# Graph edge-message layer: layer norm, gathered tables, one-hot aggregation, residual

A Trainium2 kernel in raw Bass, and a series of changes to it. Each change is traced through the code, then its result is given.

The kernel normalises the rows of `x` in chunks of 7 blocks and multiplies them by parts of `w1` to build `table_a` and `table_b` in DRAM. It then walks the edges in groups of 512, adds the edge product and the table rows, applies ReLU and sums the messages into `aggr` through one-hot matmuls, and ends with a layer norm and a residual. Each engine runs its own queue, with `Fori` loops and a branch on `crooked`: the `If` path uses 64-column windows and the `Else` path scans all of `aggr`. In the opening, the vector queue computes `mean`, variance and scale, the pool queue subtracts the mean, the tensor queue transposes and multiplies, and the scalar queue takes square roots and copies out of PSUM. Hand-counted semaphores such as `s_mean`, `s_centred`, `s_turned`, `s_h_cols`, `s_tab` and `s_plan` order the reuse of SBUF buffers and PSUM banks between queues.

## The inputs

The reference program's inputs, by name, type and shape:

~~~text
x: float32 [12500, 128]
src: int32 [200000]
dst: int32 [200000]
edge_attr_128: float32 [200000, 128]
L0_gnn_W1: float32 [384, 128]
L0_gnn_b1: float32 [128]
L0_gnn_ln_gamma: float32 [128]
L0_gnn_ln_beta: float32 [128]
~~~

## The kernel

This version passes the check below. Parts that the changes do not touch are left out, as marked.

~~~python
from contextlib import ExitStack
import concourse.bass as bass
from concourse import mybir
F32 = mybir.dt.float32
I32 = mybir.dt.int32
ALU = mybir.AluOpType
ACT = mybir.ActivationFunctionType
AX = mybir.AxisListType
P = 128
H = 128
EPS = 1e-5
SUB = 4
GROUP = P * SUB
UNROLL = 4
WIN = 64
LEAD = 128
X_LEAD = 3
AHEAD = 5
WIDE = 512
CHUNK = 7
def past(value, n):
    return not isinstance(value, int) or value >= n
def build(nc, x, src, dst, edge_attr, w1, b1, gamma, beta, out):
    N, E = x.shape[0], edge_attr.shape[0]
    BLOCKS = -(-N // P)
    LAST_ROWS = N - (BLOCKS - 1) * P
    FULL_GROUPS = E // GROUP
    GROUPS = -(-E // GROUP)
    ROUNDS = -(-GROUPS // UNROLL)
    TAIL_START = E - GROUP
    TAIL_DONE = (FULL_GROUPS * GROUP - TAIL_START) // SUB
    QUADS = 4
    ROWS = -(-GROUPS // QUADS)
    ID_ROWS = QUADS * ROWS
    PER_GROUP = P // UNROLL
    CHUNKS = BLOCKS // CHUNK
    ALL_BLOCKS = ROUNDS - 1 + AHEAD
    WIDES = -(-(BLOCKS * P) // WIDE)
    ID_LOADS = 2 + ROWS - (FULL_GROUPS - (QUADS - 1) * ROWS)
    LEFT = GROUPS - (ROUNDS - 1) * UNROLL
# ... lines 41 to 44 left out
    table_a = nc.dram_tensor("table_a", (BLOCKS * P, H), F32)
    table_b = nc.dram_tensor("table_b", (ALL_BLOCKS * P, H), F32)
    ctx = ExitStack()
    with ctx:
        def sb(name, shape, dt=F32):
            return ctx.enter_context(nc.sbuf_tensor(name, shape, dt))
        def bank(name):
            return ctx.enter_context(nc.psum_tensor(name, [P, 512], F32))
        def sem(name):
            return ctx.enter_context(nc.semaphore(name))
# ... lines 55 to 69 left out
        w_c = sb("w_c", [P, H])
        b1_all = sb("b1_all", [P, H])
        gamma_all = sb("gamma_all", [P, H])
        beta_all = sb("beta_all", [P, H])
        flag = sb("flag", [1, 1], I32)
        centred = sb("centred", [P, 2, CHUNK, H])
        mean = sb("mean", [P, CHUNK])
        h_cols = sb("h_cols", [P, 2, CHUNK, P])
        a_out = sb("a_out", [P, 2, CHUNK, H])
        b_first = sb("b_first", [P, AHEAD, H])
        halves = sb("halves", [P, CHUNK, 6])
        pair_sum = sb("pair_sum", [P, CHUNK, 2])
        pair_gap = sb("pair_gap", [P, CHUNK])
# ... lines 83 to 116 left out
        ps_sum = bank("ps_sum")
        ps_fin = bank("ps_fin")
        ps_sums = [ps_sum[:, 0:WIN], ps_fin[:, P:P + WIN]]
        ps_total, ps_hb, ps_b = ps_fin[:, 0:P], ps_fin[:, 2 * P:3 * P], ps_fin[:, 3 * P:4 * P]
        ps_turn = [[ps_edge[0], ps_edge[1]], [ps_hot[0], ps_hot[1]]]
        ps_tab = [[ps_pre[0], ps_pre[1]], [ps_sum, ps_fin]]
        ps_ids = [[ps_pre[0], ps_pre[1], ps_sum, ps_fin], [ps_edge[0], ps_edge[1], ps_hot[0], ps_hot[1]]]
        s_weights = sem("s_weights")
        s_ids = [sem("s_ids_src"), sem("s_ids_dst")]
        s_x = [sem("s_x0"), sem("s_x1")]
        s_pad = sem("s_pad")
        s_const = sem("s_const")
        s_cast = [sem("s_cast_src"), sem("s_cast_dst")]
# ... lines 130 to 197 left out
        def node_rows(tensor, c):
            return tensor[bass.ds(c * (CHUNK * P), CHUNK * P), :].rearrange("(b p) f -> p b f", p=P)
        def group_rows(start):
            return edge_attr[bass.ds(start, GROUP), :].rearrange("(p k) f -> p (k f)", p=P)
        def start_of(i, u):
            if isinstance(i, int) and i * UNROLL + u >= FULL_GROUPS:
                return TAIL_START
            return i * (UNROLL * GROUP) + u * GROUP
        def x_block(b):
            return x_all[:, bass.ds(b, 1), :].rearrange("p o f -> p (o f)")
        def before(i, u):
            return (i, u - 1) if u else (i - 1, UNROLL - 1)
        def after(i, u, n):
            return (i, u + n) if u + n < UNROLL else (i + 1, u + n - UNROLL)
        @block.sync
        def _(sp):
            def load_x(c, par):
                if not isinstance(c, int) or c < CHUNKS - 1:
                    sp.dma_start(x_all[:, bass.ds(c * CHUNK, CHUNK), :], node_rows(x, c)).then_inc(s_x[par], 16)
                else:
                    first = (CHUNKS - 1) * CHUNK
                    sp.dma_start(x_all[:, first:BLOCKS - 1, :],
                                 x[first * P:(BLOCKS - 1) * P, :].rearrange("(b p) f -> p b f", p=P)
                                 ).then_inc(s_x[par], 16)
                    sp.wait_ge(s_pad, 1)
                    sp.dma_start(x_all[0:LAST_ROWS, BLOCKS - 1, :], x[(BLOCKS - 1) * P:N, :]
                                 ).then_inc(s_x[par], 16)
            def load_ids(a, ids):
                full = FULL_GROUPS - (QUADS - 1) * ROWS
                sp.dma_start(ids_i[0:ROWS, a, 0:QUADS - 1, :],
                             ids[0:(QUADS - 1) * ROWS * GROUP].rearrange("(q r e) -> r q e", q=QUADS - 1, r=ROWS)
                             ).then_inc(s_ids[a], 16)
                sp.dma_start(ids_i[0:full, a, QUADS - 1, :],
                             ids[(QUADS - 1) * ROWS * GROUP:FULL_GROUPS * GROUP].rearrange("(r e) -> r e", r=full)
                             ).then_inc(s_ids[a], 16)
                for r in range(full, ROWS):
                    sp.dma_start(ids_i[r:r + 1, a, QUADS - 1, :],
                                 ids[TAIL_START:E].rearrange("(r e) -> r e", r=1)).then_inc(s_ids[a], 16)
            load_x(0, 0)
            load_ids(1, dst)
            load_x(1, 1)
            load_ids(0, src)
            sp.dma_start(w_a[:, :], w1[0:H, :]).then_inc(s_weights, 16)
            sp.dma_start(w_b[:, :], w1[H:2 * H, :]).then_inc(s_weights, 16)
            sp.dma_start(w_c[:, :], w1[2 * H:3 * H, :]).then_inc(s_weights, 16)
            for tile, row in ((b1_all, b1), (gamma_all, gamma), (beta_all, beta)):
                sp.dma_start(tile[:, :], row.rearrange("(o f) -> o f", o=1).to_broadcast([P, H])
                             ).then_inc(s_weights, 16)
            def next_x(pair, par):
                sp.wait_ge(s_x[par], pair * 16)
                load_x(pair * 2 + par, par)
            def store_a(pair, par):
                for kept in s_a_kept:
                    sp.wait_ge(kept, pair * 2 + par + 1)
                sp.dma_start(node_rows(table_a, pair * 2 + par), a_out[:, par, :, :]).then_inc(s_a_stored[par], 16)
# ... lines 253 to 267 left out
            with sp.If(crooked < 1):
                def step(i, u):
                    g = i * UNROLL + u
                    if past(i, 1):
                        sp.wait_ge(s_edge_turned, g - UNROLL + 1)
                    sp.dma_start(edges[:, u, :], group_rows(start_of(i, u))).then_inc(s_edges[u], 16)
                    if past(i, 1):
                        sp.wait_ge(s_pre, g - UNROLL + 1)
                    if u == 0:
                        sp.wait_ge(s_b_stored, 16 if isinstance(i, int) and i < 2 else (i - 1) * 16)
                    base = sp.value_load(base_i[0:1, bass.ds(g, 1)], min_val=0, max_val=N - 1)
                    sp.dma_start(b_win[0:WIN, u, :], table_b[bass.ds(base, WIN), :]).then_inc(s_b_win[u], 16)
                sp.wait_ge(s_zero, 1)
                for i in range(3):
# ... lines 282 to 296 left out
            with sp.Else():
                def load(g, start):
                    sp.wait_ge(g_turned, g)
                    sp.dma_start(edges[:, 0, :], group_rows(start)).then_inc(g_edges, 16)
# ... lines 301 to 303 left out
                with sp.Fori(0, BLOCKS - 1) as b:
                    sp.wait_ge(s_out, b + 1)
                    sp.dma_start(out[bass.ds(b * P, P), :], out_rows[:, :]).then_inc(s_out_stored, 16)
                sp.wait_ge(s_out, BLOCKS)
                sp.dma_start(out[(BLOCKS - 1) * P:N, :], out_rows[0:LAST_ROWS, :]).then_inc(s_out_stored, 16)
                sp.wait_ge(s_out_stored, BLOCKS * 16)
        @block.gpsimd
        def _(pool):
            pool.memset(ident[:, :], 0.0).then_inc(s_const, 1)
            pool.memset(ones[:, :], 1.0).then_inc(s_const, 1)
            pool.iota(even[:, :], pattern=[[ROWS * PER_GROUP, QUADS]], base=0, channel_multiplier=PER_GROUP,
                      allow_small_or_imprecise_dtypes=True).then_inc(s_const, 1)
            pool.memset(eps[:, :], EPS).then_inc(s_const, 1)
            pool.wait_ge(s_const, 4)
            pool.affine_select(out=ident[:, :], in_=ident[:, :], compare_op=ALU.not_equal, fill=1.0,
                               base=0, pattern=[[-1, P]], channel_multiplier=1).then_inc(s_const, 1)
            pool.memset(x_all[:, BLOCKS - 1:ALL_BLOCKS, :], 0.0).then_inc(s_pad, 1)
            pool.iota(count[:, :], pattern=[[1, WIDE]], base=0, channel_multiplier=0,
                      allow_small_or_imprecise_dtypes=True)
# ... lines 323 to 326 left out
            pool.memset(onehot[:, :, :, :], 0.0).then_inc(s_zero, 1)
            def chunk(c, par):
                pool.wait_ge(s_mean, c + 1)
                if past(c, 2):
                    pool.wait_ge(s_turned, c - 1)
                pool.tensor_tensor(centred[:, par, :, :], x_all[:, bass.ds(c * CHUNK, CHUNK), :],
                                   mean[:, :].unsqueeze(2).to_broadcast([P, CHUNK, H]), ALU.subtract
                                   ).then_inc(s_centred, 1)
            chunk(0, 0)
            chunk(1, 1)
            with pool.Fori(1, CHUNKS // 2) as pair:
                for par in range(2):
                    chunk(pair * 2 + par, par)
            pool.wait_ge(s_planned, 3)
            crooked = pool.value_load(flag[0:1, 0:1], min_val=0, max_val=ID_ROWS)
            for par in range(2):
                pool.wait_ge(s_a_stored[par], (CHUNKS // 2) * 16)
            with pool.If(crooked < 1):
                def step(i, u):
                    pool.wait_ge(s_picks, i * UNROLL + u + 1)
                    if past(i, 1):
                        pool.wait_ge(s_z, (i - 1) * UNROLL + u + 1)
                    pool.sem_inc(s_gate_pool, 1)
                    for k in range(SUB):
                        pool.indirect_dma_start(
                            a_rows[:, u, k, :], None, table_a[:, :],
                            bass.IndirectOffsetOnAxis(ap=picks[:, u, k:k + 1], axis=0),
                        ).then_inc(s_a_rows[u][k], 16)
                for u in range(UNROLL):
                    step(0, u)
                with pool.Fori(1, ROUNDS - 1) as i:
                    for u in range(UNROLL):
                        step(i, u)
                for u in range(LEFT):
                    step(ROUNDS - 1, u)
            with pool.Else():
                pool.wait_ge(s_b_stored, (BLOCKS - AHEAD + 1) * 16)
                with pool.Fori(0, GROUPS) as g:
                    pool.wait_ge(g_picks, (g + 1) * 2)
                    pool.wait_ge(g_z2, g)
                    pool.sem_inc(s_gate_pool, 1)
                    for k in range(SUB):
                        pool.indirect_dma_start(
# ... lines 370 to 376 left out
        @block.tensor
        def _(pe):
            pe.wait_ge(s_const, 5)
            def turn_ids(a):
                pe.wait_ge(s_cast[a], 1)
                for q in range(QUADS):
                    for k in range(SUB):
                        mm = pe.transpose(ps_ids[a][q][:, k * ROWS:(k + 1) * ROWS],
                                          ids_f[0:ROWS, a, q, k::SUB], ident[0:ROWS, 0:ROWS])
                    mm.then_inc(s_ids_turned, 1)
            turn_ids(1)
            turn_ids(0)
            pe.wait_ge(s_diag, 2)
            pe.wait_ge(s_ids_kept, 2 * QUADS)
            for q in range(QUADS):
                pe.matmul(ps_sum[:, q * ROWS:(q + 1) * ROWS], ones[0:ROWS, :], diagonal[0:ROWS, q, 0:ROWS],
                          start=True, stop=True)
            for q in range(QUADS):
                mm = pe.matmul(ps_fin[0:1, 0:1], bad[0:ROWS, q:q + 1], ones[0:ROWS, 0:1],
                               start=(q == 0), stop=(q == QUADS - 1))
            mm.then_inc(s_plan, 1)
            pe.wait_ge(s_weights, 96)
            def turn_chunk(c, par):
                pe.wait_ge(s_centred, c + 1)
                if past(c, 2):
                    pe.wait_ge(s_h_cols, c - 1)
                for k in range(CHUNK):
                    mm = pe.transpose(ps_turn[par][k // 4][:, (k % 4) * P:(k % 4 + 1) * P],
                                      centred[:, par, k, :], ident[:, :])
                mm.then_inc(s_turned, 1)
            def table_chunk(c, par):
                pe.wait_ge(s_h_cols, c + 1)
                if past(c, 2):
                    for kept in s_a_kept:
                        pe.wait_ge(kept, c - 1)
                for k in range(CHUNK):
                    mm = pe.matmul(ps_tab[par][k // 4][:, (k % 4) * H:(k % 4 + 1) * H],
                                   h_cols[:, par, k, :], w_a[:, :], start=True, stop=True)
                mm.then_inc(s_tab, 1)
            turn_chunk(0, 0)
            turn_chunk(1, 1)
            table_chunk(0, 0)
            pe.wait_ge(s_plan_kept, 1)
            for k in range(AHEAD):
                mm = pe.matmul(ps_tab[1][k // 4][:, (k % 4) * H:(k % 4 + 1) * H],
                               h_cols[:, 0, k, :], w_b[:, :], start=True, stop=True)
            mm.then_inc(s_b_first, 1)
            pe.wait_ge(s_b_first_kept, 1)
            with pe.Fori(1, CHUNKS // 2) as pair:
# ... lines 426 to 430 left out
            crooked = pe.value_load(flag[0:1, 0:1], min_val=0, max_val=ID_ROWS)
            pe.wait_ge(s_h_cols, CHUNKS)
            for kept in s_a_kept:
                pe.wait_ge(kept, CHUNKS)
            def turn_total(b):
                pe.wait_ge(s_staged, b + 1)
                if past(b, 1):
                    pe.wait_ge(s_total, b)
                pe.transpose(ps_total, staged[:, :], ident[:, :]).then_inc(s_fin_turned, 1)
            def turn_hb(j):
                pe.wait_ge(s_hb, j + 1)
                if past(j, 1):
                    pe.wait_ge(s_b_kept, j)
                pe.transpose(ps_hb, hb_rows[:, :], ident[:, :]).then_inc(s_hb_turned, 1)
            def table_b_block(j):
                pe.wait_ge(s_hb_cols, j + 1)
                pe.matmul(ps_b, hb_cols[:, :], w_b[:, :], start=True, stop=True).then_inc(s_b_tab, 1)
            with pe.If(crooked < 1):
                def turn(i, u):
# ... lines 450 to 476 left out
                def sums(i, u):
                    g = i * UNROLL + u
                    pe.wait_ge(s_msg, g + 1)
                    if past(g, 2):
                        pe.wait_ge(s_added, g - 1)
                    for k in range(SUB):
                        mm = pe.matmul(ps_sums[u % 2], msg[:, u % 2, k, :], onehot[:, u, k, 0:WIN],
                                       start=(k == 0), stop=(k == SUB - 1))
                    mm.then_inc(s_sum, 1)
                def round_(i, groups=UNROLL):
                    last = groups < UNROLL
# ... lines 488 to 509 left out
                    round_(i)
                round_(ROUNDS - 1, LEFT)
                sums(ROUNDS - 1, LEFT - 1)
                for b in (BLOCKS - 2, BLOCKS - 1):
                    turn_total(b)
            with pe.Else():
                with pe.Fori(0, BLOCKS - AHEAD) as j:
                    pe.wait_ge(s_b_kept, j)
                    turn_hb(j)
                    table_b_block(j)
                with pe.Fori(0, GROUPS) as g:
                    pe.wait_ge(g_edges, (g + 1) * 16)
                    for k in range(SUB):
                        mm = pe.transpose(ps_edge[0][:, k * P:(k + 1) * P],
                                          edges[:, 0, k * H:(k + 1) * H], ident[:, :])
                    mm.then_inc(g_turned, 1)
                    pe.wait_ge(g_cols, g + 1)
                    pe.wait_ge(g_z, g)
                    for k in range(SUB):
                        mm = pe.matmul(ps_pre[0][:, k * H:(k + 1) * H], edge_cols[:, 0, k * P:(k + 1) * P],
                                       w_c[:, :], start=True, stop=True)
                    mm.then_inc(g_pre, 1)
                    with pe.Fori(0, WIDES) as w:
                        pe.wait_ge(g_msg, g + 1)
                        pe.wait_ge(g_hot, g * WIDES + w + 1)
                        pe.wait_ge(g_added, g * WIDES + w)
                        for k in range(SUB):
                            mm = pe.matmul(ps_sum[:, :], msg[:, 0, k, :], onehot[:, k, :, :],
                                           start=(k == 0), stop=(k == SUB - 1))
                        mm.then_inc(g_sum, 1)
                with pe.Fori(0, BLOCKS) as b:
                    turn_total(b)
        @block.scalar
        def _(act):
            act.wait_ge(s_const, 5)
            def deviate_chunk(c):
                act.wait_ge(s_var, c + 1)
                if past(c, 1):
                    act.wait_ge(s_scale, c)
                act.activation(deviation[:, :], four_var[:, :], ACT.Sqrt, bias=eps[:, 0:1], scale=0.25
                               ).then_inc(s_dev, 1)
            def h_columns(c, par):
                act.wait_ge(s_turned, c + 1)
                if past(c, 2):
                    act.wait_ge(s_tab, c - 1)
                act.activation(h_cols[:, par, 0:4, :].rearrange("p b n -> p (b n)"), ps_turn[par][0][:, :], ACT.Relu)
                act.activation(h_cols[:, par, 4:CHUNK, :].rearrange("p b n -> p (b n)"),
                               ps_turn[par][1][:, 0:(CHUNK - 4) * P], ACT.Relu).then_inc(s_h_cols, 1)
            def keep_a(c, par, half):
                act.wait_ge(s_tab, c + 1)
                if past(half, 1):
                    act.wait_ge(s_a_stored[par], half * 16)
                act.wait_ge(s_scale, c + 1)
                for k in range(4, CHUNK):
                    ins = act.activation(a_out[:, par, k, :], ps_tab[par][1][:, (k - 4) * H:(k - 3) * H],
                                         ACT.Copy, scale=scale_all[:, bass.ds(c * CHUNK + k, 1)])
                ins.then_inc(s_a_kept[1], 1)
            deviate_chunk(0)
            for a, ids, at in ((1, dst_f, 0), (0, src_f, QUADS)):
                if a == 0:
                    act.wait_ge(s_ids[0], ID_LOADS * 16)
                    act.activation(ids_f[0:ROWS, 0, :, :], ids_i[0:ROWS, 0, :, :], ACT.Copy).then_inc(s_cast[0], 1)
                for q in range(QUADS):
                    act.wait_ge(s_ids_turned, at + q + 1)
                    act.activation(ids[:, q * ROWS:(q + 1) * ROWS, :].rearrange("p r k -> p k r"),
                                   ps_ids[a][q][:, 0:SUB * ROWS].rearrange("p (k r) -> p k r", k=SUB),
                                   ACT.Copy).then_inc(s_ids_kept, 1)
            deviate_chunk(1)
            h_columns(0, 0)
            deviate_chunk(2)
            h_columns(1, 1)
            keep_a(0, 0, 0)
            act.wait_ge(s_b_first_kept, 2)
            act.dma_start(table_b[0:AHEAD * P, :].rearrange("(b p) f -> p b f", p=P), b_first[:, :, :]
                          ).then_inc(s_b_stored, 16)
            with act.Fori(1, CHUNKS // 2 - 1) as pair:
                for par in range(2):
                    c = pair * 2 + par
# ... lines 588 to 593 left out
            keep_a(c - 1, 1, CHUNKS // 2 - 2)
            h_columns(c + 1, 1)
            keep_a(c, 0, CHUNKS // 2 - 1)
            keep_a(c + 1, 1, CHUNKS // 2 - 1)
            act.wait_ge(s_planned, 3)
            crooked = act.value_load(flag[0:1, 0:1], min_val=0, max_val=ID_ROWS)
            def h_of(rows, b):
                return act.activation(rows, x_block(b), ACT.Relu, bias=shift_all[:, bass.ds(b, 1)],
                                      scale=scale_all[:, bass.ds(b, 1)])
            def stage(b):
                if past(b, 1):
                    act.wait_ge(s_fin_turned, b)
                    act.wait_ge(s_total, b)
                act.activation(staged[:, :], aggr[:, bass.ds(b * P, P)], ACT.Copy).then_inc(s_staged, 1)
                h_of(h_again[:, :], b).then_inc(s_h_again, 1)
            def deviate(b):
                act.wait_ge(s_o_var, b + 1)
                if past(b, 1):
                    act.wait_ge(s_o_vec, b * 5)
                act.activation(o_dev[:, :], o_moments[:, 1:2], ACT.Sqrt, bias=eps[:, 0:1]).then_inc(s_o_dev, 1)
            def h_ahead(j):
                if past(j, 1):
                    act.wait_ge(s_hb_turned, j)
                h_of(hb_rows[:, :], j + AHEAD).then_inc(s_hb, 1)
            def store_b(j):
                act.wait_ge(s_b_kept, j + 1)
                act.dma_start(table_b[bass.ds((j + AHEAD) * P, P), :], b_rows[:, :]).then_inc(s_b_stored, 16)
            with act.If(crooked < 1):
                def columns(i, u):
                    g = i * UNROLL + u
                    act.wait_ge(s_edge_turned, g + 1)
                    if past(g, 2):
                        act.wait_ge(s_pre, g - 1)
                    act.activation(edge_cols[:, u % 2, :], ps_edge[u % 2][:, :], ACT.Copy).then_inc(s_edge_cols, 1)
                    act.wait_ge(s_hot_turned, g + 1)
                    act.activation(onehot_cols[:, u % 2, :], ps_hot[u % 2][:, :], ACT.Copy).then_inc(s_hot_cols, 1)
                def relu(i, u):
                    act.wait_ge(s_z, i * UNROLL + u + 1)
                    act.activation(msg[:, u % 2, :, :], msg[:, u % 2, :, :], ACT.Relu).then_inc(s_msg, 1)
# ... lines 633 to 654 left out
                deviate(ROUNDS - 3)
                act.wait_ge(s_added, GROUPS)
                for b in (BLOCKS - 2, BLOCKS - 1):
                    stage(b)
                    deviate(b)
            with act.Else():
                with act.Fori(0, BLOCKS - AHEAD) as j:
                    h_ahead(j)
                    store_b(j)
                with act.Fori(0, GROUPS) as g:
                    act.wait_ge(g_turned, g + 1)
                    act.activation(edge_cols[:, 0, :], ps_edge[0][:, :], ACT.Copy).then_inc(g_cols, 1)
                    act.wait_ge(g_z2, g + 1)
                    act.activation(msg[:, 0, :, :], msg[:, 0, :, :], ACT.Relu).then_inc(g_msg, 1)
# ... lines 669 to 673 left out
        def _(dve):
            def statistics(c, par, half):
                loads = 1 if not isinstance(c, int) or c < CHUNKS - 1 else 2
                dve.wait_ge(s_x[par], (half + loads) * 16)
                for k in range(CHUNK):
                    ins = dve.bn_stats(halves[:, k, :], x_block(c * CHUNK + k))
                ins.then_inc(s_vec, 1)
                dve.wait_ge(s_vec, c * 3 + 1)
                if past(c, 1):
                    dve.wait_ge(s_centred, c)
                dve.tensor_tensor(pair_gap[:, :], halves[:, :, 1], halves[:, :, 4], ALU.subtract)
                dve.tensor_tensor(pair_sum[:, :, :], halves[:, :, 1:3], halves[:, :, 4:6], ALU.add).then_inc(s_vec, 1)
                dve.wait_ge(s_vec, c * 3 + 2)
                dve.tensor_scalar(mean[:, :], pair_sum[:, :, 0], 0.5, None, ALU.mult).then_inc(s_mean, 1)
                dve.tensor_tensor(gap_sq[:, :], pair_gap[:, :], pair_gap[:, :], ALU.mult).then_inc(s_vec, 1)
                dve.wait_ge(s_vec, c * 3 + 3)
                if past(c, 1):
                    dve.wait_ge(s_dev, c)
                dve.scalar_tensor_tensor(out=four_var[:, :], in0=pair_sum[:, :, 1], scalar=4.0 / H,
                                         in1=gap_sq[:, :], op0=ALU.mult, op1=ALU.add).then_inc(s_var, 1)
            def scale_and_shift(c):
                at = bass.ds(c * CHUNK, CHUNK)
                dve.wait_ge(s_dev, c + 1)
                dve.reciprocal(scale_all[:, at], deviation[:, :]).then_inc(s_scale, 1)
                dve.wait_ge(s_scale, c + 1)
                dve.scalar_tensor_tensor(out=shift_all[:, at], in0=mean[:, :], scalar=-1.0,
                                         in1=scale_all[:, at], op0=ALU.mult, op1=ALU.mult).then_inc(s_norm, 1)
            def keep_a(c, par, half):
                dve.wait_ge(s_tab, c + 1)
                if past(half, 1):
                    dve.wait_ge(s_a_stored[par], half * 16)
                dve.tensor_tensor(a_out[:, par, 0:4, :], ps_tab[par][0][:, :].rearrange("p (b f) -> p b f", b=4),
                                  scale_all[:, bass.ds(c * CHUNK, 4)].unsqueeze(2).to_broadcast([P, 4, H]), ALU.mult
                                  ).then_inc(s_a_kept[0], 1)
            statistics(0, 0, 0)
            dve.wait_ge(s_ids[1], ID_LOADS * 16)
            dve.tensor_copy(ids_f[0:ROWS, 1, :, :], ids_i[0:ROWS, 1, :, :]).then_inc(s_cast[1], 1)
            scale_and_shift(0)
            dve.wait_ge(s_cast[1], 1)
            dve.tensor_reduce(lowest[0:ROWS, :], ids_f[0:ROWS, 1, :, :], AX.X, ALU.min).then_inc(s_range, 1)
            dve.tensor_reduce(highest[0:ROWS, :], ids_f[0:ROWS, 1, :, :], AX.X, ALU.max).then_inc(s_range, 1)
            statistics(1, 1, 0)
            dve.wait_ge(s_range, 2)
            dve.wait_ge(s_const, 5)
            for q in range(QUADS):
                ins = dve.tensor_scalar(diagonal[0:ROWS, q, 0:ROWS], ident[0:ROWS, 0:ROWS], lowest[0:ROWS, q:q + 1],
                                        None, ALU.mult)
            ins.then_inc(s_diag, 1)
            dve.tensor_tensor(highest[0:ROWS, :], highest[0:ROWS, :], lowest[0:ROWS, :], ALU.subtract
                              ).then_inc(s_range, 1)
# ... lines 724 to 726 left out
            dve.tensor_scalar(highest[0:ROWS, :], highest[0:ROWS, :], float(WIN), None, ALU.is_ge
                              ).then_inc(s_range, 1)
            dve.tensor_tensor(even[0:ROWS, :], even[0:ROWS, :], even[0:ROWS, :], ALU.mult).then_inc(s_range, 1)
            dve.wait_ge(s_range, 6)
            dve.scalar_tensor_tensor(out=bad[0:ROWS, :], in0=even[0:ROWS, :], scalar=float(LEAD * LEAD),
                                     in1=highest[0:ROWS, :], op0=ALU.is_gt, op1=ALU.max).then_inc(s_diag, 1)
            scale_and_shift(1)
            statistics(2, 0, 1)
            scale_and_shift(2)
            keep_a(0, 0, 0)
            dve.wait_ge(s_plan, 1)
            dve.tensor_copy(base_i[:, :], ps_sum[0:1, 0:ID_ROWS]).then_inc(s_planned, 1)
            dve.tensor_copy(flag[:, :], ps_fin[0:1, 0:1]).then_inc(s_planned, 1)
            dve.tensor_copy(base_all[:, :], ps_sum[:, 0:ID_ROWS]).then_inc(s_plan_kept, 1)
            dve.wait_ge(s_ids_kept, QUADS)
            dve.memset(dst_f[0:TAIL_DONE, FULL_GROUPS, :], -1.0).then_inc(s_planned, 1)
            dve.wait_ge(s_b_first, 1)
            dve.wait_ge(s_weights, 96)
            for m, nb in enumerate((4, AHEAD - 4)):
                ins = dve.tensor_tensor(b_first[:, 4 * m:4 * m + nb, :],
                                        ps_tab[1][m][:, 0:nb * H].rearrange("p (b f) -> p b f", b=nb),
                                        scale_all[:, 4 * m:4 * m + nb].unsqueeze(2).to_broadcast([P, nb, H]), ALU.mult)
            ins.then_inc(s_b_first_kept, 1)
            dve.wait_ge(s_b_first_kept, 1)
            dve.tensor_tensor(b_first[:, :, :], b_first[:, :, :],
                              b1_all[:, :].unsqueeze(1).to_broadcast([P, AHEAD, H]), ALU.add).then_inc(s_b_first_kept, 1)
            with dve.Fori(1, CHUNKS // 2 - 1) as pair:
                for par in range(2):
                    c = pair * 2 + par
                    statistics(c + 1, 1 - par, pair + par)
                    scale_and_shift(c + 1)
                    keep_a(c - 1, 1 - par, pair - 1 + par)
            statistics(CHUNKS - 1, 1, CHUNKS // 2 - 1)
            scale_and_shift(CHUNKS - 1)
            for c in range(CHUNKS - 3, CHUNKS):
                keep_a(c, c % 2, c // 2)
            dve.wait_ge(s_planned, 3)
            crooked = dve.value_load(flag[0:1, 0:1], min_val=0, max_val=ID_ROWS)
            dve.wait_ge(s_zero, 1)
            dve.wait_ge(s_ids_kept, 2 * QUADS)
            def hb_columns(j):
                dve.wait_ge(s_hb_turned, j + 1)
                if past(j, 1):
                    dve.wait_ge(s_b_tab, j)
                dve.tensor_copy(hb_cols[:, :], ps_hb).then_inc(s_hb_cols, 1)
            def keep_b(j):
                dve.wait_ge(s_b_tab, j + 1)
                dve.wait_ge(s_b_stored, (j + 1) * 16)
                dve.tensor_tensor(b_rows[:, :], ps_b, b1_all[:, :], ALU.add).then_inc(s_b_kept, 1)
            def add_h(b):
                dve.wait_ge(s_fin_turned, b + 1)
                dve.wait_ge(s_h_again, b + 1)
                if past(b, 1):
                    dve.wait_ge(s_o_vec, b * 5)
                dve.tensor_tensor(total[:, :], ps_total, h_again[:, :], ALU.add).then_inc(s_total, 1)
                dve.wait_ge(s_total, b + 1)
                dve.bn_stats(o_halves[:, :], total[:, :]).then_inc(s_o_vec, 1)
                dve.wait_ge(s_o_vec, b * 5 + 1)
                dve.sem_inc(s_gate_dve, 1)
                dve.bn_aggr(o_moments[:, :], o_halves[:, :]).then_inc(s_o_var, 1)
            def finish(b):
                dve.wait_ge(s_o_dev, b + 1)
                dve.reciprocal(o_scale[:, :], o_dev[:, :]).then_inc(s_o_vec, 1)
                if past(b, 1):
                    dve.wait_ge(s_out_stored, b * 16)
                dve.wait_ge(s_o_vec, b * 5 + 2)
                dve.tensor_scalar(out_rows[:, :], total[:, :], o_moments[:, 0:1], o_scale[:, 0:1],
                                  ALU.subtract, ALU.mult).then_inc(s_o_vec, 1)
                dve.wait_ge(s_o_vec, b * 5 + 3)
                dve.tensor_tensor(out_rows[:, :], out_rows[:, :], gamma_all[:, :], ALU.mult).then_inc(s_o_vec, 1)
                dve.wait_ge(s_o_vec, b * 5 + 4)
                dve.tensor_tensor(out_rows[:, :], out_rows[:, :], beta_all[:, :], ALU.add).then_inc(s_o_vec, 1)
                dve.wait_ge(s_o_vec, b * 5 + 5)
                dve.tensor_tensor(out_rows[:, :], out_rows[:, :], x_block(b), ALU.add).then_inc(s_out, 1)
            with dve.If(crooked < 1):
                def pick(i, u):
                    dve.tensor_copy(picks[:, u, :], src_f[:, bass.ds(i * UNROLL + u, 1), :].rearrange("p o k -> p (o k)")
                                    ).then_inc(s_picks, 1)
                def one_hot(i, u):
                    if past(i, 1):
                        dve.wait_ge(s_sum, (i - 1) * UNROLL + u + 1)
                    dve.tensor_tensor(
                        onehot[:, u, :, 0:WIN],
                        dst_f[:, bass.ds(i * UNROLL + u, 1), :].rearrange("p o k -> p (o k)").unsqueeze(2)
                        .to_broadcast([P, SUB, WIN]),
                        count[:, 0:WIN].unsqueeze(1).to_broadcast([P, SUB, WIN]),
                        ALU.is_equal).then_inc(s_hot, 1)
                def add_a(i, u):
                    g = i * UNROLL + u
                    dve.wait_ge(s_pre, g + 1)
                    for k in range(SUB):
                        dve.wait_ge(s_a_rows[u][k], (i + 1) * 16)
                    if past(g, 2):
                        dve.wait_ge(s_sum, g - 1)
                    dve.tensor_tensor(msg[:, u % 2, :, :].rearrange("p k f -> p (k f)"), ps_pre[u % 2][:, :],
                                      a_rows[:, u, :, :].rearrange("p k f -> p (k f)"), ALU.add).then_inc(s_z, 1)
                def add_sums(i, u):
                    g = i * UNROLL + u
                    base = dve.value_load(base_i[0:1, bass.ds(g, 1)], min_val=0, max_val=N - 1)
                    dve.wait_ge(s_sum, g + 1)
                    if past(g, 1):
                        dve.wait_ge(s_added, g)
                    at = aggr[:, bass.ds(base, WIN)]
                    dve.tensor_tensor(at, ps_sums[u % 2], at, ALU.add).then_inc(s_added, 1)
                def clear(j):
                    dve.tensor_copy(aggr[:, bass.ds((j + AHEAD) * P, P)], zeros[:, :])
# ... lines 833 to 854 left out
                dve.tensor_tensor(dst_f[:, :, :], dst_f[:, :, :],
                                  base_all[:, :].unsqueeze(2).to_broadcast([P, ID_ROWS, SUB]),
                                  ALU.subtract).then_inc(s_rel, 1)
                dve.memset(aggr[:, 0:AHEAD * P], 0.0)
                dve.wait_ge(s_rel, 1)
# ... lines 860 to 867 left out
                add_sums(ROUNDS - 1, LEFT - 1)
                for b in (BLOCKS - 2, BLOCKS - 1):
                    add_h(b)
                    finish(b)
            with dve.Else():
                dve.memset(aggr[:, :], 0.0)
                with dve.Fori(0, BLOCKS - AHEAD) as j:
                    hb_columns(j)
                    keep_b(j)
                with dve.Fori(0, GROUPS) as g:
                    senders = src_f[:, bass.ds(g, 1), :].rearrange("p o k -> p (o k)")
                    receivers = dst_f[:, bass.ds(g, 1), :].rearrange("p o k -> p (o k)")
                    for k in range(2 * SUB):
                        dve.wait_ge(g_rows[k], g * 16)
                    dve.tensor_copy(picks[:, 0, :], senders).then_inc(g_picks, 1)
                    dve.tensor_scalar(picks[:, 1, :], receivers, 0.0, None, ALU.max).then_inc(g_picks, 1)
                    dve.wait_ge(g_pre, g + 1)
                    for k in range(2 * SUB):
# ... lines 886 to 893 left out
                    with dve.Fori(0, WIDES) as w:
# ... lines 895 to 900 left out
                        dve.wait_ge(g_hot, g * WIDES + w + 1)
                        dve.tensor_scalar(receivers, receivers, -float(WIDE), None, ALU.add).then_inc(g_rel, 1)
                        dve.wait_ge(g_sum, g * WIDES + w + 1)
                        at = aggr[:, bass.ds(w * WIDE, WIDE)]
                        dve.tensor_tensor(at, ps_sum[:, :], at, ALU.add).then_inc(g_added, 1)
                with dve.Fori(0, BLOCKS) as b:
                    add_h(b)
                    finish(b)
_INS = ["x", "src", "dst", "edge_attr_128", "L0_gnn_W1", "L0_gnn_b1", "L0_gnn_ln_gamma", "L0_gnn_ln_beta"]
def kernel(**inputs):
# ... lines 911 to 916 left out
    for name in _INS:
        a = _np.ascontiguousarray(inputs[name])
        arrays[f"in_{name}"] = a
        args.append(nc.dram_tensor(f"in_{name}", a.shape, _mybir.dt.from_np(a.dtype), kind="ExternalInput").ap())
    shape = inputs["x"].shape
    args.append(nc.dram_tensor("out_0", shape, _mybir.dt.float32, kind="ExternalOutput").ap())
# ... lines 923 to 926 left out
~~~

## The check

Each version is built for the chip and then run in the instruction-level simulator with its race detector on. The run must end, and the outputs must be finite and agree with the reference within bounds. A version can fail by a data race (a PSUM bank conflict among them), a semaphore race, a deadlock, NaN or inf, wrong values, a read of memory that it has not written, or a refusal by the build. The simulator fills memory that was never written with NaN and refuses most reads of bytes that still belong to an earlier tile.

## Change 1, to the kernel above

~~~diff
--- before.py
+++ after.py
@@ -564,21 +564,26 @@
                     ins = act.activation(a_out[:, par, k, :], ps_tab[par][1][:, (k - 4) * H:(k - 3) * H],
                                          ACT.Copy, scale=scale_all[:, bass.ds(c * CHUNK + k, 1)])
                 ins.then_inc(s_a_kept[1], 1)
-            deviate_chunk(0)
-            for a, ids, at in ((1, dst_f, 0), (0, src_f, QUADS)):
-                if a == 0:
-                    act.wait_ge(s_ids[0], ID_LOADS * 16)
-                    act.activation(ids_f[0:ROWS, 0, :, :], ids_i[0:ROWS, 0, :, :], ACT.Copy).then_inc(s_cast[0], 1)
+            def cast_ids(a):
+                act.wait_ge(s_ids[a], ID_LOADS * 16)
+                act.activation(ids_f[0:ROWS, a, :, :], ids_i[0:ROWS, a, :, :], ACT.Copy).then_inc(s_cast[a], 1)
+            def keep_ids(a, ids, at):
                 for q in range(QUADS):
                     act.wait_ge(s_ids_turned, at + q + 1)
                     act.activation(ids[:, q * ROWS:(q + 1) * ROWS, :].rearrange("p r k -> p k r"),
                                    ps_ids[a][q][:, 0:SUB * ROWS].rearrange("p (k r) -> p k r", k=SUB),
                                    ACT.Copy).then_inc(s_ids_kept, 1)
+            act.activation(o_dev[:, :], eps[:, :], ACT.Sqrt)
+            cast_ids(1)
+            deviate_chunk(0)
+            keep_ids(1, dst_f, 0)
+            cast_ids(0)
+            h_columns(0, 0)
+            keep_ids(0, src_f, QUADS)
             deviate_chunk(1)
-            h_columns(0, 0)
+            keep_a(0, 0, 0)
             deviate_chunk(2)
             h_columns(1, 1)
-            keep_a(0, 0, 0)
             act.wait_ge(s_b_first_kept, 2)
             act.dma_start(table_b[0:AHEAD * P, :].rearrange("(b p) f -> p b f", p=P), b_first[:, :, :]
                           ).then_inc(s_b_stored, 16)
~~~

The change gives the scalar queue `cast_ids` and `keep_ids`, adds a Sqrt into `o_dev`, and moves `h_columns(0, 0)` ahead of `keep_ids(0, src_f, QUADS)` and `keep_a(0, 0, 0)` ahead of `deviate_chunk(2)`. Two things are to be checked: whether every write of `ids_f[0:ROWS, 1]` and every increment of `s_cast[1]` is ordered, and whether `s_turned` can reach 1 before `s_ids_kept` reaches `2 * QUADS`.

`cast_ids(1)` writes `ids_f[0:ROWS, 1, :, :]` on the scalar queue, and the vector queue keeps `dve.tensor_copy(ids_f[0:ROWS, 1, :, :], ids_i[0:ROWS, 1, :, :]).then_inc(s_cast[1], 1)`. Before its write the scalar queue has waited for `s_const`, raised by the pool queue, and `s_ids[1]`, raised by DMAs. The vector queue has waited for `s_x[0]`, its own `s_vec` and `s_ids[1]`. Neither waits for anything the other raises, so two engines write the same bytes unordered. Both convert the same integers, so on a chip this pair alone would leave the same ids; the race rule is broken all the same.

`h_columns(0, 0)` waits for `s_turned` at 1, from `turn_chunk(0, 0)`, which the tensor queue issues behind `pe.wait_ge(s_ids_kept, 2 * QUADS)`, a count of 8. `keep_ids(1, dst_f, 0)` gives 4. The other 4 come from `keep_ids(0, src_f, QUADS)`, queued behind `h_columns(0, 0)`. That circle is a second fault and would hang a chip. The race is met first, because neither cast needs anything from that circle, while a deadlock shows once every queue has parked.

Verdict: it fails with a data race.

Result: the version failed with a data race.

~~~text
RaceCondition: Single-core race (core 0)
WRITE(aggr) without proper synchronization with prior op WRITE(aggr) which is DVE instruction #13, but this WRITE is only synchronized with DVE instructions through #0.
Prior Instruction I-2346 : DVE TensorCopy wait:S[s_ids_dst]>=64 out=[dt.float32@aggr_set+11008:[[13056, 98], [1, 2048]]] in=[dt.int32@aggr_set+6912:[[13056, 98], [1, 2048]]]  update:S[s_cast_dst]++1
Current Instruction I-1831 : ACT Activation wait:S[s_ids_dst]>=64 out=[dt.float32@aggr_set+11008:[[13056, 98], [1, 2048]]] in=[dt.int32@aggr_set+6912:[[13056, 98], [1, 2048]], 0, 1, 0] func=ActivationFunctionType.Copy  update:S[s_cast_dst]++1
~~~

## Change 2, to the kernel above

~~~diff
--- before.py
+++ after.py
@@ -73,7 +73,7 @@
         beta_all = sb("beta_all", [P, H])
         flag = sb("flag", [1, 1], I32)
         centred = sb("centred", [P, 2, CHUNK, H])
-        mean = sb("mean", [P, CHUNK])
+        mean_all = sb("mean_all", [P, BLOCKS])
         h_cols = sb("h_cols", [P, 2, CHUNK, P])
         a_out = sb("a_out", [P, 2, CHUNK, H])
         b_first = sb("b_first", [P, AHEAD, H])
@@ -330,7 +330,8 @@
                 if past(c, 2):
                     pool.wait_ge(s_turned, c - 1)
                 pool.tensor_tensor(centred[:, par, :, :], x_all[:, bass.ds(c * CHUNK, CHUNK), :],
-                                   mean[:, :].unsqueeze(2).to_broadcast([P, CHUNK, H]), ALU.subtract
+                                   mean_all[:, bass.ds(c * CHUNK, CHUNK)].unsqueeze(2).to_broadcast([P, CHUNK, H]),
+                                   ALU.subtract
                                    ).then_inc(s_centred, 1)
             chunk(0, 0)
             chunk(1, 1)
@@ -597,6 +598,7 @@
             keep_a(c + 1, 1, CHUNKS // 2 - 1)
             act.wait_ge(s_planned, 3)
             crooked = act.value_load(flag[0:1, 0:1], min_val=0, max_val=ID_ROWS)
+            act.wait_ge(s_norm, 1)
             def h_of(rows, b):
                 return act.activation(rows, x_block(b), ACT.Relu, bias=shift_all[:, bass.ds(b, 1)],
                                       scale=scale_all[:, bass.ds(b, 1)])
@@ -679,26 +681,21 @@
                     ins = dve.bn_stats(halves[:, k, :], x_block(c * CHUNK + k))
                 ins.then_inc(s_vec, 1)
                 dve.wait_ge(s_vec, c * 3 + 1)
-                if past(c, 1):
-                    dve.wait_ge(s_centred, c)
                 dve.tensor_tensor(pair_gap[:, :], halves[:, :, 1], halves[:, :, 4], ALU.subtract)
                 dve.tensor_tensor(pair_sum[:, :, :], halves[:, :, 1:3], halves[:, :, 4:6], ALU.add).then_inc(s_vec, 1)
                 dve.wait_ge(s_vec, c * 3 + 2)
-                dve.tensor_scalar(mean[:, :], pair_sum[:, :, 0], 0.5, None, ALU.mult).then_inc(s_mean, 1)
+                dve.tensor_scalar(mean_all[:, bass.ds(c * CHUNK, CHUNK)], pair_sum[:, :, 0], 0.5, None, ALU.mult).then_inc(s_mean, 1)
                 dve.tensor_tensor(gap_sq[:, :], pair_gap[:, :], pair_gap[:, :], ALU.mult).then_inc(s_vec, 1)
                 dve.wait_ge(s_vec, c * 3 + 3)
                 if past(c, 1):
                     dve.wait_ge(s_dev, c)
                 dve.scalar_tensor_tensor(out=four_var[:, :], in0=pair_sum[:, :, 1], scalar=4.0 / H,
                                          in1=gap_sq[:, :], op0=ALU.mult, op1=ALU.add).then_inc(s_var, 1)
-            def scale_and_shift(c):
-                at = bass.ds(c * CHUNK, CHUNK)
+            def scale(c):
                 dve.wait_ge(s_dev, c + 1)
-                dve.reciprocal(scale_all[:, at], deviation[:, :]).then_inc(s_scale, 1)
+                dve.reciprocal(scale_all[:, bass.ds(c * CHUNK, CHUNK)], deviation[:, :]).then_inc(s_scale, 1)
+            def keep_a(c, par, half):
                 dve.wait_ge(s_scale, c + 1)
-                dve.scalar_tensor_tensor(out=shift_all[:, at], in0=mean[:, :], scalar=-1.0,
-                                         in1=scale_all[:, at], op0=ALU.mult, op1=ALU.mult).then_inc(s_norm, 1)
-            def keep_a(c, par, half):
                 dve.wait_ge(s_tab, c + 1)
                 if past(half, 1):
                     dve.wait_ge(s_a_stored[par], half * 16)
@@ -708,7 +705,7 @@
             statistics(0, 0, 0)
             dve.wait_ge(s_ids[1], ID_LOADS * 16)
             dve.tensor_copy(ids_f[0:ROWS, 1, :, :], ids_i[0:ROWS, 1, :, :]).then_inc(s_cast[1], 1)
-            scale_and_shift(0)
+            scale(0)
             dve.wait_ge(s_cast[1], 1)
             dve.tensor_reduce(lowest[0:ROWS, :], ids_f[0:ROWS, 1, :, :], AX.X, ALU.min).then_inc(s_range, 1)
             dve.tensor_reduce(highest[0:ROWS, :], ids_f[0:ROWS, 1, :, :], AX.X, ALU.max).then_inc(s_range, 1)
@@ -730,9 +727,9 @@
             dve.wait_ge(s_range, 6)
             dve.scalar_tensor_tensor(out=bad[0:ROWS, :], in0=even[0:ROWS, :], scalar=float(LEAD * LEAD),
                                      in1=highest[0:ROWS, :], op0=ALU.is_gt, op1=ALU.max).then_inc(s_diag, 1)
-            scale_and_shift(1)
+            scale(1)
             statistics(2, 0, 1)
-            scale_and_shift(2)
+            scale(2)
             keep_a(0, 0, 0)
             dve.wait_ge(s_plan, 1)
             dve.tensor_copy(base_i[:, :], ps_sum[0:1, 0:ID_ROWS]).then_inc(s_planned, 1)
@@ -741,6 +738,7 @@
             dve.wait_ge(s_ids_kept, QUADS)
             dve.memset(dst_f[0:TAIL_DONE, FULL_GROUPS, :], -1.0).then_inc(s_planned, 1)
             dve.wait_ge(s_b_first, 1)
+            dve.wait_ge(s_scale, 1)
             dve.wait_ge(s_weights, 96)
             for m, nb in enumerate((4, AHEAD - 4)):
                 ins = dve.tensor_tensor(b_first[:, 4 * m:4 * m + nb, :],
@@ -754,12 +752,14 @@
                 for par in range(2):
                     c = pair * 2 + par
                     statistics(c + 1, 1 - par, pair + par)
-                    scale_and_shift(c + 1)
                     keep_a(c - 1, 1 - par, pair - 1 + par)
+                    scale(c + 1)
             statistics(CHUNKS - 1, 1, CHUNKS // 2 - 1)
-            scale_and_shift(CHUNKS - 1)
+            scale(CHUNKS - 1)
             for c in range(CHUNKS - 3, CHUNKS):
                 keep_a(c, c % 2, c // 2)
+            dve.scalar_tensor_tensor(out=shift_all[:, 0:BLOCKS], in0=mean_all[:, :], scalar=-1.0,
+                                     in1=scale_all[:, 0:BLOCKS], op0=ALU.mult, op1=ALU.mult).then_inc(s_norm, 1)
             dve.wait_ge(s_planned, 3)
             crooked = dve.value_load(flag[0:1, 0:1], min_val=0, max_val=ID_ROWS)
             dve.wait_ge(s_zero, 1)
~~~

The change keeps every chunk's mean in `mean_all`, drops the wait on `s_centred`, splits `scale` from the shift, and computes `shift_all` in one instruction after the last `keep_a`. Two things are to be checked: whether no `mean_all` slice is rewritten while the pool queue's `chunk` may read it, and whether that one increment of `s_norm` orders `shift_all` before every `h_of`.

`statistics` for chunk `c` writes 7 columns, `mean_all[:, bass.ds(c * CHUNK, CHUNK)]`. It is called for 0, 1 and 2 in the opening, for 3 to `CHUNKS - 2` as `c + 1` in the `Fori`, and once for `CHUNKS - 1`. Every slice therefore has one write, and `chunk` reads slice `c` behind `pool.wait_ge(s_mean, c + 1)`. The pool instruction reads nothing else that `statistics` writes, so the removed wait guarded only the shared `mean`, which is gone.

The write of `shift_all[:, 0:BLOCKS]` stands behind the last `keep_a`, which waits for `s_scale` at `CHUNKS`: every reciprocal is done. It also waits for `s_tab` at `CHUNKS`, a count that runs back through `s_h_cols`, `s_turned` and `s_centred` to `s_mean` at `CHUNKS`: every mean is stored. `act.wait_ge(s_norm, 1)` stands ahead of `def h_of`, hence ahead of the calls in `stage` and `h_ahead`, and the one increment satisfies it. The scalar queue's `h_columns` and `keep_a`, which feed `s_tab` and `s_a_stored`, precede that wait, so no circle forms.

Verdict: it passes the check.

Result: the version passed the check.

## Change 3, to the kernel above

~~~diff
--- before.py
+++ after.py
@@ -597,6 +597,7 @@
             keep_a(c + 1, 1, CHUNKS // 2 - 1)
             act.wait_ge(s_planned, 3)
             crooked = act.value_load(flag[0:1, 0:1], min_val=0, max_val=ID_ROWS)
+            act.wait_ge(s_norm, 1)
             def h_of(rows, b):
                 return act.activation(rows, x_block(b), ACT.Relu, bias=shift_all[:, bass.ds(b, 1)],
                                       scale=scale_all[:, bass.ds(b, 1)])
@@ -658,7 +659,7 @@
                     stage(b)
                     deviate(b)
             with act.Else():
-                with act.Fori(0, BLOCKS - AHEAD) as j:
+                with act.Fori(0, ROUNDS - 1) as j:
                     h_ahead(j)
                     store_b(j)
                 with act.Fori(0, GROUPS) as g:
@@ -679,8 +680,6 @@
                     ins = dve.bn_stats(halves[:, k, :], x_block(c * CHUNK + k))
                 ins.then_inc(s_vec, 1)
                 dve.wait_ge(s_vec, c * 3 + 1)
-                if past(c, 1):
-                    dve.wait_ge(s_centred, c)
                 dve.tensor_tensor(pair_gap[:, :], halves[:, :, 1], halves[:, :, 4], ALU.subtract)
                 dve.tensor_tensor(pair_sum[:, :, :], halves[:, :, 1:3], halves[:, :, 4:6], ALU.add).then_inc(s_vec, 1)
                 dve.wait_ge(s_vec, c * 3 + 2)
~~~

The change removes the wait on `s_centred` from `statistics`, adds a scalar wait on `s_norm`, and runs the scalar queue's `Else` loop `ROUNDS - 1` times. Two things are to be checked: whether the scalar `Else` loop, if it executes, makes as many turns as its tensor and vector partners, and whether the pool queue's `chunk` has finished reading `mean` before `statistics` next writes it.

The scalar `Else` loop now turns `ROUNDS - 1` times, while `pe.Fori(0, BLOCKS - AHEAD)` and `dve.Fori(0, BLOCKS - AHEAD)` stay. Each scalar turn needs one `s_b_kept`, and `keep_b` raises it `BLOCKS - AHEAD` times. The counts agree only where `ALL_BLOCKS` equals `BLOCKS`; with more rounds, `store_b` would wait for an increment nobody makes. That is a second fault, reachable only when `crooked` is at least 1, behind the scalar queue's whole opening.

`mean` is `[P, CHUNK]`, one buffer for all chunks. The pool queue's `chunk(0, 0)` reads it behind `s_mean` at 1, and `statistics(1, 1, 0)` writes it again. Between its two writes the vector queue waits for its own `s_vec`, `s_scale` and `s_cast[1]`, for the DMAs' `s_ids[1]` and `s_x[1]`, and for `s_dev` at 1. That last count comes from `deviate_chunk(0)`, which runs behind waits for `s_const` and `s_var`, not for `s_centred`; `s_const` covers only pool instructions ahead of `chunk`. No chain reaches the end of the pool's read. The new `s_norm` wait sits on the scalar queue and orders neither side. The write can replace chunk 0's means during the 896-element subtract, long before any `Else`.

Verdict: it fails with a data race.

Result: the version failed with a data race.

~~~text
RaceCondition: Single-core race (core 0)
WRITE(mean) without proper synchronization with prior op READ(mean) which is Pool instruction #18, but this WRITE is only synchronized with Pool instructions through #10.
Prior Instruction I-667 :  PL TensorTensor wait:S[s_mean]>=1 out=[dt.float32@centred_set:[[1792, 128], [1, 896]]] in=[dt.float32@x_all_set:[[13056, 128], [1, 896]], dt.float32@mean_set:[[7, 128], [1, 7], [0, 128]]] op=AluOpType.subtract  update:S[s_centred]++1
[cut]
~~~
